# A change to a kernel

A Trainium2 kernel in Tile for eight cores. Each change is traced through the code before it is run; then its result is given, and at the end why.

## The inputs

From the reference program:

~~~python
kernel_name = 'mk_adj_resnorm_d2_adj_r2_974245'
_drawn_inputs = setup_float32
def setup_float32(seed: int=0):
    np.random.seed(seed)
    _w = jnp.asarray
    def _rec_inputs():
        import jax
        import jax.numpy as jnp
        _gk = jax.random.key(0)
        x = -0.0005207 + 1.001 * jax.random.normal(jax.random.fold_in(_gk, 1), (8192, 128), jnp.float32)
        _a = jax.random.bernoulli(jax.random.fold_in(_gk, 2), 0.000244141, (8192, 8192))
        _a = jnp.logical_or(_a, jnp.eye(8192, dtype=bool))
        _af = _a.astype(jnp.float32)
        _af = _af * jax.random.uniform(jax.random.fold_in(_gk, 3), (8192, 8192), jnp.float32, 0.05, 1)
        adj = _af
        return (x, adj)
    x, adj = _rec_inputs()
    def _L0_gnn_setup():
        import jax, jax.numpy as jnp
        import numpy as np
        ALPHA = 0.1
        N, F = (8192, 128)
        key = jax.random.key(0)
        k1, k2, k3 = jax.random.split(key, 3)
        x = jax.random.normal(k1, (N, F), dtype=jnp.float32)
        adj = jax.random.uniform(k2, (N, N), dtype=jnp.float32)
        h = jax.random.normal(k3, (N, F), dtype=jnp.float32)
        return {'x': x, 'adj': adj, 'h': h}
    _L0_gnn_all = _L0_gnn_setup()
    _L0_gnn_in = {k: v for k, v in _L0_gnn_all.items() if k in ('h',)}
    del _L0_gnn_all
    def _L1_gnn_setup():
        import jax, jax.numpy as jnp
        import numpy as np
        N = 6144
        F_IN = 128
        F_OUT = 128
        key = jax.random.key(0)
        k1, k2, k3, k4, k5, k6, k7 = jax.random.split(key, 7)
        stdv = 1.0 / np.sqrt(F_OUT)
        return {'feats': jax.random.normal(k1, (N, F_IN), dtype=jnp.float32), 'node_adj': jax.random.normal(k2, (N, N), dtype=jnp.float32), 'edge_adj': jax.random.normal(k3, (N, N), dtype=jnp.float32), 'node_weight': jax.random.uniform(k4, (2 * F_IN, F_OUT), dtype=jnp.float32, minval=-stdv, maxval=stdv), 'node_bias': jax.random.uniform(k5, (F_OUT,), dtype=jnp.float32, minval=-stdv, maxval=stdv), 'edge_weight': jax.random.uniform(k6, (F_IN, F_OUT), dtype=jnp.float32, minval=-stdv, maxval=stdv), 'edge_bias': jax.random.uniform(k7, (F_OUT,), dtype=jnp.float32, minval=-stdv, maxval=stdv)}
    _L1_gnn_all = _L1_gnn_setup()
    _L1_gnn_in = {k: v for k, v in _L1_gnn_all.items() if k in ('node_weight', 'node_bias', 'edge_weight', 'edge_bias')}
    del _L1_gnn_all
    return {'x': x, 'adj': adj, 'L0_gnn_h': _L0_gnn_in['h'], 'L1_gnn_node_weight': _L1_gnn_in['node_weight'], 'L1_gnn_node_bias': _L1_gnn_in['node_bias'], 'L1_gnn_edge_weight': _L1_gnn_in['edge_weight'], 'L1_gnn_edge_bias': _L1_gnn_in['edge_bias']}
def setup_float32(seed=0):
    import zlib
    import numpy as np
    out = dict(_drawn_inputs(seed))
    spreads = {}
    factors = {}
    for name, (base, spread) in spreads.items():
        noise = np.random.default_rng([zlib.crc32(name.encode()), seed]).standard_normal(out[name].shape)
        drawn = base * np.exp(spread * noise) if base else spread * noise
        out[name] = jnp.asarray(drawn.astype(out[name].dtype))
    for name, factor in factors.items():
        out[name] = (out[name] * factor).astype(out[name].dtype)
    return out
def setup_inputs():
    return {k: jnp.asarray(v).astype(jnp.bfloat16) for k, v in setup_float32(0).items()}
~~~

## The kernel

This version passes the check below.

~~~python
import contextlib
import numpy as np
import concourse.bass as bass
from concourse import mybir
from concourse.masks import make_identity
BF = mybir.dt.bfloat16
F32 = mybir.dt.float32
U32 = mybir.dt.uint32
ALU = mybir.AluOpType
ACT = mybir.ActivationFunctionType
ET = mybir.EngineType
GROUP = [list(range(8))]
IU = [(0, 0, 128), (1, 0, 128), (2, 0, 128), (3, 0, 96), (3, 96, 128)]
JU = [[0], [1], [2], [3], [4, 5], [6, 7]]
def input_shard_spec():
    s = ("core_a", "core_b", "hbm")
    return {"adj": (s, None), "L0_gnn_h": (s, None)}
def kernel(tc, ins, outs):
    nc = tc.nc
    x, adj, h = ins["x"], ins["adj"], ins["L0_gnn_h"]
    wn, bn = ins["L1_gnn_node_weight"], ins["L1_gnn_node_bias"]
    we, be = ins["L1_gnn_edge_weight"], ins["L1_gnn_edge_bias"]
    out = outs[0]
    V, S, T, G = nc.vector, nc.scalar, nc.tensor, nc.gpsimd
    pid = nc.sync.partition_id()
    adj_v = adj.rearrange("(g r k) (q m) -> k g q r m", g=4, r=32, k=8, q=4, m=2048)
    x_v = x.rearrange("(p c k) f -> p c (k f)", c=8, p=128, k=8)
    out_v = out.rearrange("(c p k) f -> p c k f", c=8, p=128, k=8)
    with contextlib.ExitStack() as es:
        const = es.enter_context(tc.sbuf_pool(name="const", bufs=1))
        xgp = es.enter_context(tc.sbuf_pool(name="xg", bufs=1))
        work = es.enter_context(tc.sbuf_pool(name="work", bufs=1))
        zps = es.enter_context(tc.psum_pool(name="zp", bufs=2))
        accs = es.enter_context(tc.psum_pool(name="acc", bufs=1))
        sgA = es.enter_context(tc.sbuf_pool(name="sgA", bufs=4))
        raw_stack = contextlib.ExitStack()
        rawp = raw_stack.enter_context(tc.sbuf_pool(name="raw", bufs=1))
        adjT = [const.tile([128, 8, 4, 256, 2], BF, name=f"adjT{u}") for u in range(4)]
        adjT32 = [t[:].rearrange("p c b i e -> p (c b i e)").bitcast(U32).rearrange(
            "p (cb g r) -> p cb g r", cb=32, g=8) for t in adjT]
        xs = xgp.tile([128, 8, 1024], BF, name="xs", offset=0)
        x1l = const.tile([128, 8, 128], BF, name="x1l")
        x1g = [const.tile([128, 8, len(ks), 128], BF, name=f"x1g{u}") for u, ks in enumerate(JU)]
        lh = const.tile([128, 2, 8, 128], BF, name="lh")
        res = const.tile([128, 8, 128], BF, name="res")
        wp_t = const.tile([128, 128], BF, name="wp")
        wn_t = const.tile([128, 128], BF, name="wn")
        we_t = const.tile([128, 128], BF, name="we")
        bias = const.tile([128, 2, 128], BF, name="bias")
        warm = const.tile([128, 128], BF, name="warm")
        eps1 = const.tile([128, 1], F32, name="eps1")
        eps2 = const.tile([128, 1], F32, name="eps2")
        id32 = const.tile([128, 128], F32, name="id32")
        idb = const.tile([128, 128], BF, name="idb")
        V.memset(warm[:], 0.0)
        S.preload_act_table_set("natural_log_exp_and_others")
        raws = {}
        SLOT = {(k, g): v for k in range(8) for g, v in enumerate({0: (0, 1, 2, 3), 1: (0, 1, 2, 0), 2: (3, 1, 2, 0)}.get(k, (1, 2, 0, 3)))}
        def load(k, g):
            raw = rawp.tile([128, 2048], BF, name="raw", tag=f"raw{SLOT[k, g]}")
            nc.sync.dma_start(out=raw[:], in_=adj_v[k, g])
            raws[k, g] = raw
        def load_lh(a, b):
            nc.sync.dma_start(out=lh[:, 0, a:b], in_=x[bass.ds(pid * 1024, 1024), :].rearrange("(p k) f -> p k f", k=8)[:, a:b])
            nc.sync.dma_start(out=lh[:, 1, a:b], in_=h.rearrange("(p k) f -> p k f", k=8)[:, a:b])
        def load_x(c):
            nc.sync.dma_start(out=xs[:, c], in_=x_v[:, c])
        G.memset(eps1[:], 1e-5 / 0.81)
        G.memset(eps2[:], 1e-5)
        make_identity(nc, id32[:])
        G.tensor_copy(out=idb[:], in_=id32[:])
        def residual(E, a):
            t = work.tile([128, 2, 128], F32, name="rt", tag="u")
            E.tensor_scalar(out=t[:], in0=lh[:, 1, a:a + 2], scalar1=0.1 / 0.9, scalar2=None, op0=ALU.mult)
            E.scalar_tensor_tensor(out=res[:, a:a + 2], in0=lh[:, 0, a:a + 2], scalar=1 / 0.9, in1=t[:], op0=ALU.mult, op1=ALU.add)
        def transposes(k, gs=range(4), parts=1):
            u, ki = k // 2, k % 2
            n = 32 // parts
            for g in gs:
                r32 = raws[k, g][:].bitcast(U32).rearrange("p (r cb) -> p cb r", r=32, cb=32)
                for o in range(0, 32, n):
                    V.transpose(out=adjT32[u][:, o:o + n, ki * 4 + g], in_=r32[:, o:o + n])
        zt = {}
        def ph1(k):
            u, ki = k // 2, k % 2
            zt[k] = zps.tile([128, 128], F32, name="z")
            for t in range(64):
                c, kk = t // 8, t % 8
                T.matmul(zt[k][:], lhsT=adjT[u][:, c, kk // 2, ki * 128:(ki + 1) * 128, kk % 2],
                         rhs=xs[:, c, kk * 128:(kk + 1) * 128], start=(t == 0), stop=False)
            T.matmul(zt[k][:], lhsT=idb[:], rhs=res[:, k], start=False, stop=True)
        def ph1_part(k, r0, r1):
            u, ki = k // 2, k % 2
            if r0 == 0:
                zt[k, "T"] = zps.tile([128, 128], F32, name="z")
            for t in range(64):
                c, kk = t // 8, t % 8
                T.matmul(zt[k, "T"][:, r0:r1], lhsT=xs[:, c, kk * 128:(kk + 1) * 128],
                         rhs=adjT[u][:, c, kk // 2, ki * 128 + r0:ki * 128 + r1, kk % 2],
                         start=(r0 == 0 and t == 0), stop=(r1 == 128 and t == 63), skip_group_check=True)
        def ph1_turn(k):
            zT = work.tile([128, 128], F32, name="zT", tag="x2")
            S.copy(out=zT[:], in_=zt[k, "T"][:])
            zt[k] = zps.tile([128, 128], F32, name="z")
            T.matmul(zt[k][:], lhsT=idb[:], rhs=res[:, k], start=True, stop=False)
            T.matmul(zt[k][:], lhsT=zT[:], rhs=id32[:], start=False, stop=True)
        def small(tag):
            return work.tile([128, 1], F32, name=tag, bufs=2)
        def ln1(k):
            z = zt[k]
            junk = work.tile([128, 128], BF, name="junk")
            sm, nm, sq, lg, rs, nr = (small(t) for t in ("sm", "nm", "sq", "lg", "rs", "nr"))
            S.activation(out=junk[:], in_=z[:], func=ACT.Identity, accum_out=sm[:])
            S.mul(nm[:], sm[:], -1.0 / 128)
            S.activation(out=junk[:], in_=z[:], func=ACT.Square, bias=nm[:], accum_out=sq[:])
            S.activation(out=lg[:], in_=sq[:], func=ACT.Ln, scale=1.0 / 128, bias=eps1[:])
            S.activation(out=rs[:], in_=lg[:], func=ACT.Exp, scale=-0.5)
            S.activation(out=nr[:], in_=nm[:], func=ACT.Copy, scale=rs[:])
            S.activation(out=x1l[:, k], in_=z[:], func=ACT.Identity, scale=rs[:], bias=nr[:])
        def exchange(u):
            ks = JU[u]
            with tc.collective(replica_groups=GROUP, shared_outs=[x1g[u][:]], sems=1) as cc:
                (recv,) = cc.sems
                inc = cc.remote_dma_broadcast_einops(x1g[u][:], x1l[:, ks[0]:ks[0] + len(ks)], remote_sem=recv,
                                                     repeat="R (a b) k f -> S (R a) b k f", sizes={"a": 16, "b": 8})
                cc.wait_inc(recv, inc, acquire=[x1g[u][:]])
        acc = {}
        for i in range(4):
            w = 256 if i < 3 else 192
            a = accs.tile([128, 512], F32, name=f"ps{i}")
            acc[i, "p"], acc[i, "s"] = (a, 0), (a, w)
        a = accs.tile([128, 512], F32, name="e01")
        acc[0, "e"], acc[1, "e"] = (a, 0), (a, 256)
        a = accs.tile([128, 512], F32, name="e2")
        acc[2, "e"] = (a, 0)
        again = {(3, "e"): (acc[0, "e"][0], 0), (4, "p"): (acc[0, "p"][0], 0), (4, "s"): (acc[0, "p"][0], 64),
                 (4, "e"): (acc[2, "p"][0], 0)}
        acc.update(again)
        ed4 = acc[1, "p"][0]
        adjv = [t[:].rearrange("p c b (k i) e -> p c b k i e", k=2) for t in adjT]
        def width(i):
            return 2 * (IU[i][2] - IU[i][1])
        opened = set()
        def warmup(n):
            for _ in range(4 * n):
                T.matmul(acc[3, "p"][0][:, 0:128], lhsT=warm[:], rhs=warm[:], start=True, stop=True)
        def mm(i, nm, off, w, rhs, last):
            a, o = acc[i, nm]
            bank = (id(a), (i, nm) in again)
            st = bank not in opened
            opened.add(bank)
            out_ = a[:, o + off:o + off + rhs.free_size()]
            if len(rhs.shape) == 3:
                out_ = out_.rearrange("p (k i) -> p k i", k=2)
            T.matmul(out_, lhsT=w, rhs=rhs, start=st, stop=last, skip_group_check=True)
        sg = {}
        def signs(pool, i, js, c0, cs, ks):
            u, r0, r1 = IU[i]
            e0, n = js[0] % 2, len(js)
            w = 128 * len(ks) if ks else width(i)
            pt = pool.tile([128, cs, w, n], BF, name="pt")
            st = pool.tile([128, cs, w, n], BF, name="st")
            sg[i, js, c0, ks] = (pt, st)
            if r1 - r0 == 128:
                o = (ks[0] % 2) * 128 if ks else 0
                blk = adjT[u][:, c0:c0 + cs, js[0] // 2, o:o + w, e0:e0 + n]
                pv, sv = pt[:], st[:]
            else:
                blk = adjv[u][:, c0:c0 + cs, js[0] // 2, :, r0:r1].rearrange("p c k i e -> p c k (i e)")
                pv, sv = (t[:].rearrange("p c (k i) e -> p c k (i e)", k=2) for t in (pt, st))
            V.tensor_scalar(out=pv, in0=blk, scalar1=0.0, scalar2=None, op0=ALU.is_gt)
            V.tensor_scalar(out=sv, in0=blk, scalar1=0.0, scalar2=None, op0=ALU.is_lt)
        done_e = set()
        UJ = {k: (u, k - ks[0]) for u, ks in enumerate(JU) for k in ks}
        def x1w(c, kj):
            u, e = UJ[kj]
            return x1g[u][:, c, e]
        def edge(i, c, kj, ks=None):
            u, r0, r1 = IU[i]
            if ks is None:
                off, rhs = 0, adjv[u][:, c, kj // 2, :, r0:r1, kj % 2]
            else:
                off = (ks[0] % 2) * 128
                rhs = adjT[u][:, c, kj // 2, off:off + 128 * len(ks), kj % 2]
            mm(i, "e", off, x1w(c, kj), rhs, kj == 7 and c == 7)
        def edge_blocks(blocks):
            blocks = list(blocks)
            while blocks:
                ki, kj = blocks.pop(0)
                ks = [ki]
                if (ki ^ 1, kj) in blocks:
                    blocks.remove((ki ^ 1, kj))
                    ks = sorted([ki, ki ^ 1])
                for c in range(8):
                    edge(ki // 2, c, kj, ks)
                done_e.update((k, kj) for k in ks)
        def products(i, js, c0, cs, which, rows, only=None):
            for c in range(c0, c0 + cs):
                for e, kj in enumerate(js):
                    if only is not None and kj != only:
                        continue
                    if "e" in which:
                        ks = [k for k in (2 * i, 2 * i + 1) if (k, kj) not in done_e] if i < 3 else None
                        if ks != []:
                            edge(i, c, kj, ks)
                    if "p" in which:
                        pt, st = sg[i, js, c0, rows]
                        o = (rows[0] % 2) * 128 if rows else 0
                        mm(i, "p", o, x1w(c, kj), pt[:, c - c0, :, e], c == 7 and kj == 7)
                        mm(i, "s", o, x1w(c, kj), st[:, c - c0, :, e], c == 7 and kj == 7)
        fin = {}
        def evac_ps(i):
            pb = work.tile([128, width(i)], BF, name=f"pb{i // 4}")
            nb = work.tile([128, width(i)], BF, name=f"nb{i // 4}")
            for t, nm in ((pb, "p"), (nb, "s")):
                a, o = acc[i, nm]
                S.copy(out=t[:], in_=a[:, o:o + width(i)])
            fin[i] = {"p": pb, "n": nb}
        def evac_e(i):
            eb = work.tile([128, width(i)], BF, name=f"eb{i // 4}")
            a, o = acc[i, "e"]
            S.copy(out=eb[:], in_=a[:, o:o + width(i)])
            fin[i]["e"] = eb
        def node_mm(i):
            u_, r0, r1 = IU[i]
            w = r1 - r0
            nd = zps.tile([w, 2, 128], F32, name="z")
            for k in range(2):
                sl = slice(k * w, (k + 1) * w)
                T.matmul(nd[:, k], lhsT=fin[i]["p"][:, sl], rhs=wp_t[:], start=True, stop=False)
                T.matmul(nd[:, k], lhsT=fin[i]["n"][:, sl], rhs=wn_t[:], start=False, stop=True)
            r = work.tile([w, 2, 128], F32, name="r")
            V.tensor_tensor(out=r[:], in0=nd[:], in1=bias[0:w, 0:1].broadcast_to([w, 2, 128]), op=ALU.add)
            V.scalar_tensor_tensor(out=r[:], in0=r[:], scalar=0.0, in1=res[r0:r1, 2 * u_:2 * u_ + 2], op0=ALU.max, op1=ALU.add)
            fin[i]["r"] = r
        def edge_mm(i):
            w = width(i) // 2
            ed = zps.tile([w, 2, 128], F32, name="z")
            for k in range(2):
                T.matmul(ed[:, k], lhsT=fin[i]["e"][:, k * w:(k + 1) * w], rhs=we_t[:], start=True, stop=True)
            fin[i]["ed"] = ed
        def rstd(mv, w, n):
            lg = work.tile([w, n], F32, name="lg2")
            rs = work.tile([w, n], F32, name="rs2")
            S.activation(out=lg[:], in_=mv[:, :, 1], func=ACT.Ln, bias=eps2[0:w])
            S.activation(out=rs[:], in_=lg[:], func=ACT.Exp, scale=-0.5)
            return rs
        def ln2_a(i):
            u_, r0, r1 = IU[i]
            w = r1 - r0
            u = work.tile([w, 2, 128], F32, name="u", tag="u")
            V.tensor_tensor(out=u[:], in0=fin[i]["r"][:], in1=fin[i]["ed"][:], op=ALU.add)
            bst = work.tile([w, 2, 6], F32, name="bst")
            mv = work.tile([w, 2, 2], F32, name="bmv")
            for k in range(2):
                V.bn_stats(out=bst[:, k], in_=u[:, k])
            for k in range(2):
                V.bn_aggr(out=mv[:, k], in_=bst[:, k])
            fin[i]["ln"] = (u, mv, rstd(mv, w, 2))
        def ln2_b(i):
            u, mv, rs = fin[i]["ln"]
            u_, r0, r1 = IU[i]
            x2 = work.tile([r1 - r0, 2, 128], BF, name="x2", tag="x2")
            for k in range(2):
                V.tensor_scalar(out=x2[:, k], in0=u[:, k], scalar1=mv[:, k, 0:1], scalar2=rs[:, k:k + 1],
                                op0=ALU.subtract, op1=ALU.mult)
            gather(i, x2[:], "R p k f -> S p R k f")
        def gather(i, x2, pattern, **kw):
            u_, r0, r1 = IU[i]
            g = gat[r0:r1, :, 2 * u_:2 * u_ + 2]
            with tc.collective(replica_groups=GROUP, shared_outs=[g], sems=1) as cc:
                (recv,) = cc.sems
                inc = cc.remote_dma_broadcast_einops(g, x2, remote_sem=recv, repeat=pattern, **kw)
                cc.wait_inc(recv, inc, acquire=[g])
            nc.sync.dma_start(out=out_v[r0:r1, :, 2 * u_:2 * u_ + 2], in_=g)
        def last_node():
            nd = zps.tile([64, 128], F32, name="z")
            T.matmul(nd[:], lhsT=fin[4]["p"][:], rhs=wp_t[:], start=True, stop=False)
            T.matmul(nd[:], lhsT=fin[4]["n"][:], rhs=wn_t[:], start=False, stop=True)
            r = work.tile([64, 128], F32, name="r", tag="r")
            rb = work.tile([64, 128], BF, name="rb")
            V.tensor_tensor(out=r[:], in0=nd[:], in1=bias[0:64, 0], op=ALU.add)
            V.tensor_scalar(out=rb[:], in0=r[:], scalar1=0.0, scalar2=None, op0=ALU.max)
            fin[4]["r"] = rb
        def last_pre():
            ed = ed4[0:64, 0:128]
            T.matmul(ed, lhsT=idb[0:64, 0:64], rhs=fin[4]["r"][:], start=True, stop=False, skip_group_check=True)
            for k in range(2):
                T.matmul(ed4[32 * k:32 * k + 32, 0:128], lhsT=idb[:, 96:128], rhs=res[:, 6 + k], start=False, stop=False,
                         skip_group_check=True)
        def last():
            evac_e(4)
            ed = ed4[0:64, 0:128]
            T.matmul(ed, lhsT=fin[4]["e"][:], rhs=we_t[:], start=False, stop=True, skip_group_check=True)
            bst = work.tile([64, 6], F32, name="bst4")
            mv = work.tile([64, 1, 2], F32, name="bmv4")
            V.bn_stats(out=bst[:], in_=ed)
            V.bn_aggr(out=mv[:, 0], in_=bst[:])
            rs = rstd(mv, 64, 1)
            x2 = work.tile([64, 128], BF, name="x24", tag="junk")
            V.tensor_scalar(out=x2[:], in0=ed, scalar1=mv[:, 0, 0:1], scalar2=rs[:, 0:1], op0=ALU.subtract, op1=ALU.mult)
            gather(4, x2[:], "R (k p) f -> S p R k f", sizes={"k": 2, "p": 32})
        fill = {0: [(0, 0)], 1: [(1, 0)], 2: [(0, 1), (1, 1), (2, 0), (2, 1)],
                3: [(3, 0), (3, 1), (0, 2), (1, 2), (2, 2), (3, 2)],
                4: [(4, 0), (4, 1), (0, 3), (1, 3), (2, 3), (3, 3)],
                5: [(5, 0), (5, 1), (4, 2), (5, 2), (4, 3), (5, 3)],
                6: [(0, 4), (1, 4), (0, 5), (1, 5)], 7: [(2, 4), (3, 4), (2, 5), (3, 5)]}
        E0, E1 = (0, (0,), 0, 8, (0,)), (0, (1,), 0, 8, (0,))
        E2 = [(0, (0, 1), c0, 4, (1,)) for c0 in (0, 4)]
        E3, E4 = ([(1, (0, 1), c0, 4, (k,)) for c0 in (0, 4)] for k in (2, 3))
        def early_signs(*es):
            for i, js, c0, cs, rows in es:
                signs(sgA, i, js, c0, cs, rows)
        def early(*es, only=None):
            for i, js, c0, cs, rows in es:
                products(i, js, c0, cs, "ps", rows, only)
        steps = []
        steps += [(i, (0, 1), c0, 8, "e", None) for i in (0, 1) for c0 in (0,)]
        for i, w in ((0, "pse"), (1, "pse"), (2, "pse"), (3, "pse"), (4, "ps"), (4, "e")):
            for js in ((0, 1), (2, 3), (4, 5), (6, 7))[i < 2:]:
                cs = 8 if i == 4 else 2
                steps += [(i, js, c0, cs, w, None) for c0 in range(0, 8, cs)]
        need = [s for s in steps if "p" in s[4]]
        st = dict(done=0, signed=0, cur=0)
        pos_of = {s[:3] + s[5:]: n_ for n_, s in enumerate(need)}
        todo = []
        def sign_to(n, pools):
            while st["signed"] < min(n, len(need)):
                signs(pools[st["signed"] % len(pools)], *need[st["signed"]][:4], need[st["signed"]][5])
                st["signed"] += 1
        def run_step(ahead):
            s = steps[st["done"]]
            i, js, c0, cs, w, rows = s
            if "p" in w:
                st["cur"] = pos_of[s[:3] + s[5:]] + 1
            sign_to(st["cur"] + ahead, (sgA, sgB))
            for t in [t for t in todo if t[0] <= st["done"]]:
                todo.remove(t)
                t[1]()
            products(*s)
            st["done"] += 1
            d = st["done"]
            if js[-1] == 7 and c0 + cs == 8:
                if w == "pse":
                    tasks = (0, evac_ps), (0, evac_e), (2, node_mm), (3, edge_mm), (5, ln2_a), (6, ln2_b)
                    if i == 3:
                        tasks = (0, evac_ps), (0, evac_e), (1, node_mm), (2, edge_mm), (3, ln2_a), (3, ln2_b)
                elif w == "ps":
                    tasks = (0, evac_ps), (2, lambda i: last_node()), (4, lambda i: last_pre())
                else:
                    tasks = ()
                for dt, f in tasks:
                    todo.append((d + dt, lambda f=f, i=i: f(i)))
        with tc.manual_schedule(engines={ET.PE, ET.DVE, ET.Activation, ET.Pool, ET.SP}):
            load_x(0)
            for g in range(4):
                load(0, g)
            for c in range(1, 8):
                if c == 6:
                    load_lh(0, 2)
                load_x(c)
            for k in range(1, 8):
                for g in range(4):
                    load(k, g)
                    if (k, g) == (2, 3):
                        load_lh(2, 4)
                    if (k, g) == (3, 3):
                        load_lh(4, 8)
                if k == 5:
                    nc.sync.dma_start(out=wp_t[:], in_=wn[0:128, :])
                    nc.sync.dma_start(out=wn_t[:], in_=wn[128:256, :])
                    nc.sync.dma_start(out=we_t[:], in_=we[:, :])
                    for n_, v in enumerate((bn, be)):
                        nc.sync.dma_start(out=bias[:, n_], in_=v.rearrange("(o f) -> o f", o=1).broadcast_to([128, 128]))
            warmup(24)
            def after(k):
                ln1(k)
                for u, ks in enumerate(JU):
                    if ks[-1] == k:
                        exchange(u)
            transposes(0)
            early_signs(E0)
            residual(V, 0)
            ph1(0)
            after(0)
            warmup(6)
            transposes(1, parts=2)
            early_signs(*E2)
            ph1_part(1, 0, 32)
            ph1_part(1, 32, 64)
            edge_blocks([(0, 0)])
            early(E0)
            ph1_part(1, 64, 128)
            edge_blocks([(1, 0)])
            ph1_turn(1)
            after(1)
            early(*E2, only=0)
            transposes(2, (0, 1), parts=2)
            transposes(2, (2, 3), parts=2)
            residual(V, 2)
            ph1_part(2, 0, 64)
            ph1_part(2, 64, 128)
            edge_blocks([(2, 0)])
            ph1_turn(2)
            after(2)
            early_signs(E1)
            edge_blocks([(0, 1), (1, 1), (2, 1)])
            early(E1)
            early(*E2, only=1)
            transposes(3, (0, 1))
            early_signs(E3[0])
            transposes(3, (2,))
            early_signs(E3[1])
            transposes(3, (3,))
            early(*E3)
            for k in range(3, 8):
                if k > 3:
                    transposes(k)
                if k in (4, 6):
                    residual(V, k)
                if k == 6:
                    early_signs(*E4)
                ph1(k)
                after(k)
                edge_blocks(fill.get(k, ()))
                if k == 6:
                    early(*E4)
            for k in range(8):
                G.tensor_tensor(out=res[:, k], in0=x1l[:, k], in1=bias[:, 1], op=ALU.add)
            gat = xgp.tile([128, 8, 8, 128], BF, name="gat", offset=0)
            raw_stack.close()
            sgB = es.enter_context(tc.sbuf_pool(name="sgB", bufs=4, reuse_waits="tile"))
            while st["done"] < len(steps):
                run_step(5)
            for t in todo:
                t[1]()
            last()
~~~

## The check

Each version is built for the chip and then run in the instruction-level simulator with its race detector on. The run must end, and the outputs must be finite and agree with the reference within bounds. A version can fail by a data race, a semaphore race, a deadlock, NaN or inf, wrong values, a read of memory that it has not written, or a refusal by the build. The simulator fills memory that was never written with NaN and refuses most reads of bytes that still belong to an earlier tile. Tile gives a tile its slot at its first write; tiles of one tag take their slots in the order in which the code first writes them, while other ready work may be reordered; a deadlock over slots is found when the kernel is built.

## Change 1, to the kernel above

~~~diff
--- before.py
+++ after.py
@@ -10,7 +10,9 @@
 ACT = mybir.ActivationFunctionType
 ET = mybir.EngineType
 GROUP = [list(range(8))]
-IU = [(0, 0, 128), (1, 0, 128), (2, 0, 128), (3, 0, 96), (3, 96, 128)]
+LP = 24
+LW = 2 * LP
+IU = [(0, 0, 128), (1, 0, 128), (2, 0, 128), (3, 0, 128 - LP), (3, 128 - LP, 128)]
 JU = [[0], [1], [2], [3], [4, 5], [6, 7]]
 def input_shard_spec():
     s = ("core_a", "core_b", "hbm")
@@ -48,6 +50,7 @@
         we_t = const.tile([128, 128], BF, name="we")
         bias = const.tile([128, 2, 128], BF, name="bias")
         warm = const.tile([128, 128], BF, name="warm")
+        sel = const.tile([128, 2, LW], BF, name="sel")
         eps1 = const.tile([128, 1], F32, name="eps1")
         eps2 = const.tile([128, 1], F32, name="eps2")
         id32 = const.tile([128, 128], F32, name="id32")
@@ -65,10 +68,13 @@
             nc.sync.dma_start(out=lh[:, 1, a:b], in_=h.rearrange("(p k) f -> p k f", k=8)[:, a:b])
         def load_x(c):
             nc.sync.dma_start(out=xs[:, c], in_=x_v[:, c])
+        G.memset(sel[:], 0.0)
         G.memset(eps1[:], 1e-5 / 0.81)
         G.memset(eps2[:], 1e-5)
         make_identity(nc, id32[:])
         G.tensor_copy(out=idb[:], in_=id32[:])
+        for k in range(2):
+            G.tensor_copy(out=sel[:, k, k * LP:(k + 1) * LP], in_=id32[:, 128 - LP:128])
         def residual(E, a):
             t = work.tile([128, 2, 128], F32, name="rt", tag="u")
             E.tensor_scalar(out=t[:], in0=lh[:, 1, a:a + 2], scalar1=0.1 / 0.9, scalar2=None, op0=ALU.mult)
@@ -124,22 +130,22 @@
                 inc = cc.remote_dma_broadcast_einops(x1g[u][:], x1l[:, ks[0]:ks[0] + len(ks)], remote_sem=recv,
                                                      repeat="R (a b) k f -> S (R a) b k f", sizes={"a": 16, "b": 8})
                 cc.wait_inc(recv, inc, acquire=[x1g[u][:]])
+        def width(i):
+            return 2 * (IU[i][2] - IU[i][1])
         acc = {}
         for i in range(4):
-            w = 256 if i < 3 else 192
+            w = width(i)
             a = accs.tile([128, 512], F32, name=f"ps{i}")
             acc[i, "p"], acc[i, "s"] = (a, 0), (a, w)
         a = accs.tile([128, 512], F32, name="e01")
         acc[0, "e"], acc[1, "e"] = (a, 0), (a, 256)
         a = accs.tile([128, 512], F32, name="e2")
         acc[2, "e"] = (a, 0)
-        again = {(3, "e"): (acc[0, "e"][0], 0), (4, "p"): (acc[0, "p"][0], 0), (4, "s"): (acc[0, "p"][0], 64),
+        again = {(3, "e"): (acc[0, "e"][0], 0), (4, "p"): (acc[0, "p"][0], 0), (4, "s"): (acc[0, "p"][0], LW),
                  (4, "e"): (acc[2, "p"][0], 0)}
         acc.update(again)
         ed4 = acc[1, "p"][0]
         adjv = [t[:].rearrange("p c b (k i) e -> p c b k i e", k=2) for t in adjT]
-        def width(i):
-            return 2 * (IU[i][2] - IU[i][1])
         opened = set()
         def warmup(n):
             for _ in range(4 * n):
@@ -274,32 +280,31 @@
                 cc.wait_inc(recv, inc, acquire=[g])
             nc.sync.dma_start(out=out_v[r0:r1, :, 2 * u_:2 * u_ + 2], in_=g)
         def last_node():
-            nd = zps.tile([64, 128], F32, name="z")
+            for k in range(2):
+                T.matmul(ed4[0:LW, 0:128], lhsT=sel[:, k], rhs=res[:, 6 + k], start=(k == 0), stop=False, skip_group_check=True)
+            nd = zps.tile([LW, 128], F32, name="z")
             T.matmul(nd[:], lhsT=fin[4]["p"][:], rhs=wp_t[:], start=True, stop=False)
             T.matmul(nd[:], lhsT=fin[4]["n"][:], rhs=wn_t[:], start=False, stop=True)
-            r = work.tile([64, 128], F32, name="r", tag="r")
-            rb = work.tile([64, 128], BF, name="rb")
-            V.tensor_tensor(out=r[:], in0=nd[:], in1=bias[0:64, 0], op=ALU.add)
+            r = work.tile([LW, 128], F32, name="r", tag="r")
+            rb = work.tile([LW, 128], BF, name="rb", tag="eb0")
+            V.tensor_tensor(out=r[:], in0=nd[:], in1=bias[0:LW, 0], op=ALU.add)
             V.tensor_scalar(out=rb[:], in0=r[:], scalar1=0.0, scalar2=None, op0=ALU.max)
             fin[4]["r"] = rb
         def last_pre():
-            ed = ed4[0:64, 0:128]
-            T.matmul(ed, lhsT=idb[0:64, 0:64], rhs=fin[4]["r"][:], start=True, stop=False, skip_group_check=True)
-            for k in range(2):
-                T.matmul(ed4[32 * k:32 * k + 32, 0:128], lhsT=idb[:, 96:128], rhs=res[:, 6 + k], start=False, stop=False,
-                         skip_group_check=True)
+            ed = ed4[0:LW, 0:128]
+            T.matmul(ed, lhsT=idb[0:LW, 0:LW], rhs=fin[4]["r"][:], start=False, stop=False, skip_group_check=True)
         def last():
             evac_e(4)
-            ed = ed4[0:64, 0:128]
+            ed = ed4[0:LW, 0:128]
             T.matmul(ed, lhsT=fin[4]["e"][:], rhs=we_t[:], start=False, stop=True, skip_group_check=True)
-            bst = work.tile([64, 6], F32, name="bst4")
-            mv = work.tile([64, 1, 2], F32, name="bmv4")
+            bst = work.tile([LW, 6], F32, name="bst4")
+            mv = work.tile([LW, 1, 2], F32, name="bmv4")
             V.bn_stats(out=bst[:], in_=ed)
             V.bn_aggr(out=mv[:, 0], in_=bst[:])
-            rs = rstd(mv, 64, 1)
-            x2 = work.tile([64, 128], BF, name="x24", tag="junk")
+            rs = rstd(mv, LW, 1)
+            x2 = work.tile([LW, 128], BF, name="x24", tag="junk")
             V.tensor_scalar(out=x2[:], in0=ed, scalar1=mv[:, 0, 0:1], scalar2=rs[:, 0:1], op0=ALU.subtract, op1=ALU.mult)
-            gather(4, x2[:], "R (k p) f -> S p R k f", sizes={"k": 2, "p": 32})
+            gather(4, x2[:], "R (k p) f -> S p R k f", sizes={"k": 2, "p": LP})
         fill = {0: [(0, 0)], 1: [(1, 0)], 2: [(0, 1), (1, 1), (2, 0), (2, 1)],
                 3: [(3, 0), (3, 1), (0, 2), (1, 2), (2, 2), (3, 2)],
                 4: [(4, 0), (4, 1), (0, 3), (1, 3), (2, 3), (3, 3)],
@@ -346,7 +351,7 @@
                     if i == 3:
                         tasks = (0, evac_ps), (0, evac_e), (1, node_mm), (2, edge_mm), (3, ln2_a), (3, ln2_b)
                 elif w == "ps":
-                    tasks = (0, evac_ps), (2, lambda i: last_node()), (4, lambda i: last_pre())
+                    tasks = (0, evac_ps), (1, lambda i: last_node()), (3, lambda i: last_pre())
                 else:
                     tasks = ()
                 for dt, f in tasks:
~~~

### Trace

1. Hunks in order.
 - `LP = 24`, `LW = 48`; `IU[3]` becomes (3, 0, 104) and `IU[4]` (3, 104, 128).
 - New const tile `sel` [128, 2, 48] BF, with a Pool memset and two Pool copies from `id32`.
 - `width` moves above `acc`. `w = width(i)` sets the "s" offset in ps0..ps3, and (4,"s") goes to ps0 column 48.
 - `last_node` gains two matmuls into `ed4` (bank ps1), and `rb` takes tag `eb0`.
 - `last_pre` loses two matmuls, and its `start` becomes False.
 - `last` goes from 64 rows to 48; the gather's p goes from 32 to 24.
 - `last_node` and `last_pre` move one step earlier.

2. Names and offsets. `width` reads only `IU`, a module global, so the move is safe. `width(i)` is 256 for i = 0..2, 208 for i = 3 and 48 for i = 4. Bank ps3 holds p in 0..207 and s in 208..415, below 512. In ps0, (4,"p") is 0..47 and (4,"s") 48..95. (3,"e") takes 0..207 of e01, and (4,"e") takes 0..47 of ps2. Nothing overlaps.

3. Do these shared banks start properly? For (4,"p") the key is `(id(a), True)`, not yet opened, so `start` is True and clears the bits of the ps0 bank over all four quadrants (M = 128). The first (4,"s") matmul then has start False on clear bits and overwrites, as the Trainium skill's PSUM page states for two groups on disjoint columns. For ps3, p comes first with start True and s follows at 208. The bank holding (3,"e") also opens under its own True key. The warmup writes to ps3 columns 0..127 precede all of this, and the opening start clears their bits.

4. Views at r0 = 104. For i = 4, `blk = adjv[u][:, c0:c0 + cs, js[0] // 2, :, r0:r1]` has i = 24 and e = 2, with i stepping 2 elements, so `(i e)` merges to 48 contiguous. `pt` is [128, 8, 48, 2], which `(k i)` with k = 2 splits into i = 24. For i = 3 the tile is [128, 2, 208, 2], with i = 104. Bytes per tile are 1536 and 1664, under the 2048 of the other `pt` tiles, so the slots do not grow. The edge rhs for i = 3 is [128, 2, 104], `free_size` 208, and its output is split with k = 2. These agree.

5. Node and edge products for i = 3. `sl` is 0..103 and then 104..207 of `pb0`, which is [128, 208]. The output is `nd` [104, 2, 128] from partition 0, and `bias[0:104]` and `res[0:104, 6:8]` also start at 0. No engine operand begins at partition 104; only `gat[104:128]` and `out_v[104:128]` do, and both are DMA operands.

6. Who writes `sel`? `G.memset(sel[:], 0.0)` covers all of it, then for k = 0 columns 0..23 and for k = 1 columns 24..47 receive `id32[:, 104:128]`, after `make_identity`. All 128 partitions are used in place and the operands are SBUF, so Pool is legal. Tile tracks the overlap of memset and copy, and each copy reads and writes the same partitions, so no partition crosses between cores after the identity is built. The result is sel[104 + j, k, 24k + j] = 1 and zero elsewhere.

7. Is the selected row the right one? The matmul gives out[m] = sum over p of sel[p, k, m] * res[p, 6 + k]. Row 24k + j therefore gets res[104 + j, 6 + k], and the rows of the other k get 0 times finite values. `fin[4]["p"]` columns come from `pt`'s `(k i)` order, so column 24k + j is the same node. The gather's `(k p)` with p = 24 matches as well.

8. Accumulation in `ed4`. The order is sel k = 0 with start True, sel k = 1, the identity times `rb`, then `we_t` with stop. All four write partitions 0..47, columns 0..127. The first clears quadrants 0 and 1 of ps1. Could another start in that bank fall between? After step (1,"pse") ends nothing in `mm` names ps1, since `again` uses e01, ps0 and ps2. `nd` lives in `zps`, which is another bank. The old content of ps1 was copied out by `evac_ps(1)`, many steps earlier and tracked on the same tile. The K = 48 operands `idb[0:48, 0:48]` and `rb` both start at partition 0.

9. Does `res[:, 6 + k]` hold the final value? The Pool loop `G.tensor_tensor(out=res[:, k], in0=x1l[:, k], in1=bias[:, 1], op=ALU.add)` is written before the steps, so the earlier read in `last_node` still follows it, and Tile gives the wait.

10. Tag `eb0`, `bufs=1`: can `rb` deadlock or overwrite? Let d be `done` after the last (3,"pse") step. `evac_e(3)` runs at d and `edge_mm(3)`, the last reader of that eb0 tile, at d + 2. The four (4,"ps") steps make `done` d + 4, so `evac_ps(4)` is at d + 4, `last_node` at d + 5 and `last_pre` at d + 7. The write of `rb` on VectorE waits for PE matmuls issued three steps earlier, and those depend only on `evac_e(3)`. There is no cycle. `evac_e(4)` uses `eb1`, so nothing asks for `eb0` while `rb` is live. If tags instead went by variable name, `eb0` would simply be a new slot.

11. Schedule shift. `last_pre` at d + 7 precedes the eighth and last of these steps, where before it was left to the final `todo` loop. It needs `rb`, from `last_node` two steps earlier. `nd` needs pb1 and nb1, copied at d + 4 before it. Tag "r" is freed by `ln2_a(3)` at d + 3. The two `z` slots hold nd(3) and ed(3), last read at d + 1 and d + 3, so the third fits.

12. Tail. `bst` [48, 6], `mv` [48, 1, 2], `eps2[0:48]`, `lg2` and `rs2` all agree with w = 48. `bn_stats` reads PSUM after the stop matmul through the tracked tile. Space: `sel` adds 192 bytes, and `rb` gives up its own 256-byte slot.

13. The two last gathers. Their regions are `gat[0:104, :, 6:8]` and `gat[104:128, :, 6:8]`, disjoint, together the full 128 rows. `x2` for i = 3 is [104, 2, 128] and for i = 4 is [48, 128], 2 times 24. Could 104 or 24 rows upset the transfer? The Trainium skill's DMA page says the engine count follows from divisors (13 for 104 rows), while a completion is still brought to the full increment; it sets no multiple-of-16 rule for a plain copy. Here `inc` is returned by the call and handed to `wait_inc`, so the waited number is no constant of the old split. The same page warns of a later SBUF dim that steps whole partitions, and `(k p)` puts k after p on the source side, with a step of 24 partitions. How `remote_dma_broadcast_einops` cuts that is not printed. The verdict cannot rest on it; for k, 24 instead of 32 changes only the step.

14. Weighing: every constant 32, 64 and 96 tied to the split was replaced, and the earlier start in `ed4` meets no later start in its bank. The riskiest new access is `rb` in the `eb0` slot, closed by `edge_mm(3)` at d + 2 before `last_node` at d + 5. What remains open is the unprinted splitting of 104-row and 24-row remote transfers, which could be refused. The forecast is a pass.

Verdict before the run: it passes the check (chance of passing: 84 in 100).

### Result

The version passed the check.

## Why change 1 passed

A near version was refused by the build:

~~~text
ValueError: Not enough space for pool "raw" with 16 kb per partition, max_allocated=0 in MemoryType.SB. There was 15.96875 kb per partition left
Pool allocated at kernel.py:51
~~~

From that version to this one:

~~~diff
--- before.py
+++ after.py
@@ -287,5 +287,5 @@
             T.matmul(nd[:], lhsT=fin[4]["n"][:], rhs=wn_t[:], start=False, stop=True)
             r = work.tile([LW, 128], F32, name="r", tag="r")
-            rb = work.tile([LW, 128], BF, name="rb")
+            rb = work.tile([LW, 128], BF, name="rb", tag="eb0")
             V.tensor_tensor(out=r[:], in0=nd[:], in1=bias[0:LW, 0], op=ALU.add)
             V.tensor_scalar(out=rb[:], in0=r[:], scalar1=0.0, scalar2=None, op0=ALU.max)
~~~

It passes because `rb` borrows an existing slot. Space was the tightest point: pool `raw` holds four tags, raw0 to raw3, of [128, 2048] BF, 4 × 4096 = 16384 bytes per partition, the "16 kb" of the message. The new `sel`, [128, 2, 48] BF, costs 192 bytes; shrinking `pb1`, `nb1` and `eb1` from 64 to 48 columns gives back at most 96.

In the near version `rb = work.tile([LW, 128], BF, name="rb")` kept its own 256-byte slot. The message reports 15.96875 kb, 16352 bytes, so it was 32 bytes short. The only differing line adds `tag="eb0"`. Tiles of one tag share slots of the largest size, and `eb0` already needs 512 bytes for width 256, so `rb` costs nothing. About 16608 bytes should be left, 224 spare; no run prints that figure.

The rule on shared slots is the language's; the limit is the message's.

Sharing is safe because `edge_mm(3)`, last reader of the earlier `eb0` tile, is written at d + 2 and `last_node` at d + 5, and `evac_e(4)` takes `eb1`. The `ed4` start closes too: the first `sel` matmul with `start=(k == 0)` clears the 48 rows' quadrants, and the later ones accumulate.

On a chip. No chip run of this version is shown, and a pass in the simulator leaves that open.

The trace in hindsight. Step 10 decides the slot's lifetime, and step 12 holds the two costs that matter, 192 and 256 bytes, but never sets them against what was left and misses the up to 96 bytes that `pb1`, `nb1` and `eb1` give back.

Step 10 passes over the cost of "would simply be a new slot": with every other slot as in the near version, a new 256-byte slot leaves `raw` 32 bytes short, which the build refused. Step 10, "those depend only on `evac_e(3)`", is false: `edge_mm` also needs `we_t` and a free `z` slot, the one `ln2_a(2)` released long before.

Step 13 left open the unprinted splitting of the remote transfer; the pass settles that the build and the simulator take 104 and 24 rows.

To carry over. When a change adds a constant tile in a kernel whose pools nearly fill SBUF, total the bytes added and given back against what the last pool needs. When a tile is moved to a shared tag to pay for it, check that the tag's slot already exists, is large enough, and has its last reader written before the new tile's first write.
